# A change to a kernel

A Trainium2 kernel in raw Bass. Each change is traced through the code before it is run; then its result is given, and at the end why.

## The inputs

The reference program's inputs, by name, type and shape:

~~~text
x: float32 [4, 256, 256]
itok_BxS_13_99985: int32 [4, 256]
ctx_2048: float32 [4, 256, 256]
L0_attn_W_in: float32 [1344, 256]
L0_attn_conv_w: float32 [768, 4]
L0_attn_dt_bias: float32 [64]
L0_attn_A_log: float32 [64]
L0_attn_D: float32 [64]
L0_attn_norm_w: float32 [512]
L0_attn_W_out: float32 [256, 512]
L0_ffn_conv_w: float32 [256, 2]
L0_ffn_Wq: float32 [256, 128]
L0_ffn_Wk: float32 [256, 128]
L0_ffn_Wv: float32 [256, 256]
L0_ffn_Wg: float32 [256, 256]
L0_ffn_router_w: float32 [16, 16, 2]
L0_ffn_Wout: float32 [256, 256]
~~~

## The kernel

This version passes the check below. Parts that the changes do not touch are left out, as marked.

~~~python
from contextlib import ExitStack
import concourse.bass as bass
from concourse import mybir
ALU = mybir.AluOpType
ACT = mybir.ActivationFunctionType
F32 = mybir.dt.float32
I32 = mybir.dt.int32
BF16 = mybir.dt.bfloat16
AX_X = mybir.AxisListType.X
P = 128
B, L, D = 4, 256, 256
C = L // P
KD = D // P
HID, H, PH, N = 512, 64, 8, 128
MZ = HID // P
MX = (HID + 2 * N) // P
WIN = HID + MX * P + P
# ... lines 18 to 20 left out
QH, QK, QV = 16, 8, 16
DK, DV = 128, 256
PAIR_AT = [sum(B - d for d in range(lag)) for lag in range(B)]
# ... lines 24 to 27 left out
NS = len(SRC)
SEAM = NS + NL
NSLOT = SEAM + 1
CBM = [(0, 0)] + [x for x in SRC if x[0] > 0] + [(NL - 1, 1)]
NM = len(CBM)
USES = [NL, NL + 1]
NU = sum(USES)
NTERM = NU + C
def shape_constants():
# ... lines 37 to 55 left out
    ident = np.eye(P, dtype=np.float32)
# ... lines 57 to 62 left out
    sign = np.ones((P, 1), np.float32)
# ... lines 64 to 66 left out
def decoder_layer(nc, t, out):
    ctx = ExitStack()
    with ctx:
        def sb(name, shape, dt=F32):
            return ctx.enter_context(nc.sbuf_tensor(name, shape, dt))
        def sem(name):
            return ctx.enter_context(nc.semaphore(name))
        PS = ctx.enter_context(nc.psum_tensor("PS", [P, 8, 512], F32))
        x_all = sb("x_all", [P, C * B, D])
# ... lines 76 to 79 left out
        dt_bias = sb("dt_bias", [P, 1])
        a_log = sb("a_log", [P, 1])
        sign = sb("sign", [P, 1])
        ident = sb("ident_sb", [P, P])
# ... lines 84 to 93 left out
        mv = sb("mv", [P, B * C, 2])
        ve = sb("ve", [P, B * C])
        rs = sb("rs", [P, B * C])
        mhalf = sb("mhalf", [P, B * C])
        ones = sb("ones", [P, 1])
        avec = sb("avec", [P, 1])
# ... lines 100 to 102 left out
        dtok_all = sb("dtok_all", [P, B * C, P])
        ARENA = 28100
        arena = sb("arena", [P, ARENA])
        def places(region, at, *shapes):
            views = []
            for shape in shapes:
                size = 1
                for n in shape:
                    size *= n
                assert at + size <= region.shape[1]
                v = region[:, at:at + size]
                names = "abcde"[:len(shape)]
                if len(shape) > 1:
                    v = v.rearrange(f"p ({' '.join(names)}) -> p {' '.join(names)}",
                                    **dict(zip(names[1:], shape[1:])))
                views.append(v)
                at += size
            return views
        hT_all, acc, xc, dt_raw, sp1, sp2 = places(
            arena, 0, (KD, B * L), (MX, L), (MX, L), (B * L,), (B * L,), (B * L,))
        ex_all, src = places(arena, 0, (B, NSLOT, C, H), (C, NS, HID))
        CHUNKS = B * NSLOT * C * H + C * NS * HID
# ... lines 125 to 131 stand in the diff
         h3T_all, cacc, xc3, qk, ra, rb, vr, prod, pv, wl, eq, ind, th, cnt, sc, mu, var, rsh, nwt, osq) = places(
            arena, 0, (2, D), (E, KD, L), (2, 6), (2, 2), (2,), (2,), (2, 6), (2, 2), (2,), (2,),
            (C * B, DK), (C * B, DK), (C * B, DV), (C * B, DV), (C * B, QH), (DV,), (2, D), (KD, L), (KD, L),
            (C * (B + 1), KD, P), (2, KD, P), (2, KD, P), (2, 2 * DK), (2, 2 * DK), (2, 2 * DK), (2, DV),
            (C, NPAIR * DK), (C, NPAIR * DV), (C, NPAIR * QH), (C, NPAIR * QH), (C, B * QH), (C, B * QH),
            (C, B * QH), (C, B * QH), (C, B * QH), (C, B * QH), (C, B * QH), (C, B * QH), (C, B * DV))
        assert 2 * D + E * KD * L + 64 <= 2 * NSLOT * C * H
        pm, ogT = places(zT_all.rearrange("p m t -> p (m t)"), 0, (E, KD, L), (C, B, KD, P))
        oc, og = places(xs_all.rearrange("p i n -> p (i n)"), 0, (C, B * DV), (C, B * DV))
        OUT_BANKS = ((2, 7), (3, 4))
        def after(b, per, k):
            return per * (b + 1) + k
        def before(b, per, k):
            return per * b + k
        sems = {}
# ... lines 147 to 173 stand in the diff
        ex_sb = counted("ex_sb", 2)
        cbm_ready = counted("cbm_ready", 2)
        xsd_ready = counted("xsd_ready", 2)
        src0_ready = counted("src0_ready", 2)
        src1_ready = counted("src1_ready", 2)
        srcx_ready = counted("srcx_ready", 1)
        p_ps = counted("p_ps", NU)
        p_taken = counted("p_taken", NU)
        diag = counted("diag", 8)
        yT_ps = counted("yT_ps", 2)
        yz_ready = counted("yz_ready", 2)
        sq_ready = counted("sq_ready", 2)
        o1_ps = counted("o1_ps", 2)
# ... lines 187 to 189 left out
        masks_ready = sem("masks_ready")
# ... lines 191 to 201 left out
        set3 = sem("set3")
# ... lines 203 to 215 left out
        th_ready, prod0_ready, wl_ready, pv_pool, pv_far = (sem(n) for n in
            ("th_ready", "prod0_ready", "wl_ready", "pv_pool", "pv_far"))
        chain3 = sem("chain3")
        oc_ready, osq_ready, ocg_ready, og_ready = (sem(n) for n in
            ("oc_ready", "osq_ready", "ocg_ready", "og_ready"))
        ogT_ps, ogT_sb, o3_ps, out_ready = (sem(n) for n in ("ogT_ps", "ogT_sb", "o3_ps", "out_ready"))
        stored = sem("stored")
        def h3T_slot(j):
            return 2 * j + (j // (B // 2) if isinstance(j, int) else 0)
        def passes(eng, body):
            body(0, first=True, last=False)
            with eng.Fori(1, B - 1) as b:
                body(b, first=False, last=False)
            body(B - 1, first=False, last=True)
        def tok(ap, b):
            return ap[..., bass.ts(b, L)]
# ... lines 232 to 235 left out
        def levels_of(c):
            return [*range(NL)] if c == 0 else ["seam", *range(NL)]
        def terms(c):
            at = sum(USES[:c]) + c
            return [*range(at, at + USES[c] + 1)]
        block = ctx.enter_context(nc.Block())
        @block.sync
# ... lines 243 to 255 stand in the diff
            sp.dma_start(decay_m[:, :, :], t["decay_masks"].rearrange("p (s j) -> p s j", j=P)).then_inc(in_const, 16)
            sp.dma_start(cb_m[:, :, :], t["cb_masks"].rearrange("p (s j) -> p s j", j=P)).then_inc(in_const, 16)
            for c in range(C):
                sp.dma_start(ids[:, c * B * P:(c + 1) * B * P].rearrange("p (b t) -> p b t", b=B),
                             t["ids"][:, c * P:(c + 1) * P].partition_broadcast(P)).then_inc(in_ids, 16)
            sp.dma_start(ctxw[:, :, :, :], t["ctxT"].rearrange("e (k p) n -> p e k n", p=P)).then_inc(in_late, 16)
            sp.dma_start(w3[:, :, :], t["w3"].rearrange("(k p) n -> p k n", p=P)).then_inc(in_late, 16)
            sp.dma_start(conv3_w[:, :, :], t["conv3_w"].rearrange("(k p) w -> p k w", p=P)).then_inc(in_late, 16)
            sp.dma_start(rw[:, :, :, :], t["router_w"].partition_broadcast(P)).then_inc(in_late, 16)
            sp.dma_start(w_out3[:, :, :], t["w_out3"].rearrange("(k p) n -> p k n", p=P)).then_inc(in_late, 16)
            sp.dma_start(rot[:, :, :, :], t["rot"].rearrange("p (i s d) -> p i s d", i=C * B, s=2)).then_inc(in_late, 16)
            for c in range(C):
                for i in range(2):
                    sp.wait_ge(out_ready, 2 * c + i + 1)
                    slots = slice(c * B + 2 * i, c * B + 2 * i + 2)
                    sp.dma_start(out[2 * i:2 * i + 2, c * P:(c + 1) * P, :].rearrange("b p d -> p b d"),
                                 x_all[:, slots, :]).then_inc(stored, 16)
# ... lines 273 to 291 stand in the diff
                    pe.wait_ge(taps, before(b, 18, 6 * q + 6))
                    for m in range(2):
                        for k in range(KD):
                            col = HID + (2 * q + m) * P
# ... lines 296 to 321 stand in the diff
                mm.then_inc(tok_ps, 1)
            def in_projection(b, first, last):
# ... lines 324 to 339 stand in the diff
            pe.wait_ge(taps, after(B - 1, 18, 18))
            def exponents(b):
                pe.wait_ge(ex_sb, before(b, 2, 2))
                EX = PS[:, 0:4, :].rearrange("p a (s c h) -> p (a s) c h", c=C, h=H)
                for s in range(SEAM):
                    mm = pe.matmul(EX[:, s], decay_m[:, s, :], dtok_all[:, bass.ts(b, C), H:2 * H],
                                   start=True, stop=True)
                    if s == NS - 1:
                        mm.then_inc(ex_ps, 1)
                for c in range(C):
                    mm = pe.matmul(EX[:, SEAM, c], decay_m[:, SEAM + c, :], dtok_all[:, b * C + c, H:2 * H],
                                   start=True, stop=True)
                mm.then_inc(ex_ps, 1)
            def product(b, c, u, lv):
                if u < 2:
                    pe.wait_ge(p_taken, before(b, NU, NU))
# ... lines 356 to 376 left out
                mm.then_inc(p_ps, 1)
            def sum_terms(b, c):
                pe.wait_ge(p_taken, after(b, NU, sum(USES[:c + 1])))
                pe.wait_ge(diag, after(b, 8, 4 * c + 4))
                pe.wait_ge(yz_ready, after(b, C, c) if c else before(b, C, C))
# ... lines 382 to 386 left out
                mm.then_inc(yT_ps, 1)
            def project(b, c):
                pe.wait_ge(yz_ready, after(b, C, c + 1))
                pe.wait_ge(x1_ready, after(b, C, c) if c else before(b, C, C))
                for m in range(MZ):
                    pe.matmul(PS[:, 7, 0:D], yzT[:, c, m, :], w_out[:, m, :], start=(m == 0), stop=(m == MZ - 1))
            def square_sum(b, c):
                pe.wait_ge(sq_ready, after(b, C, c + 1))
                for m in range(MZ):
                    mm = pe.matmul(PS[:, 7, D:D + 1], sq[:, c, m, :], ones[:, :], start=(m == 0), stop=(m == MZ - 1))
                mm.then_inc(o1_ps, 1)
            def expert_transpose(j):
                pe.wait_ge(hm_ready, before(j, 1, 1))
# ... lines 400 to 405 left out
            def chunks(b, first, last):
                for c in range(C):
# ... lines 408 to 410 left out
                    for j, lv in enumerate(levels_of(c)):
# ... lines 412 to 421 left out
                        if last and c and j == 3:
                            pe.wait_ge(ex_sb, after(B - 1, 2, 2))
# ... lines 424 to 427 left out
            pe.wait_ge(in_late, 96)
            pe.wait_ge(p_taken, after(B - 1, NU, NU))
            def up(b, m):
                pe.wait_ge(hm_ready, after(b, 1, 1))
                pe.wait_ge(p_ready, before(b, 1, 1))
# ... lines 433 to 438 left out
            def down(b):
                pe.wait_ge(pm_ready, after(b, 1, 1))
                pe.wait_ge(pm_far_ready, after(b, 1, 1))
                pe.wait_ge(x2_ready, before(b, 1, 1))
# ... lines 443 to 448 left out
            def retention_transpose(b):
                pe.wait_ge(h3T_sb, before(b, 1, 1))
# ... lines 451 to 456 left out
            def retention_project(b):
                pe.wait_ge(xc3_ready, after(b, 1, 1))
                pe.wait_ge(pr_sb, before(b, 1, 1))
# ... lines 460 to 484 left out
            for c in range(C):
                pe.wait_ge(og_ready, c + 1)
                for i in range(2):
                    if c:
                        pe.wait_ge(ogT_sb, i + 1)
                    for b in range(2):
                        for k in range(KD):
                            col = (b * KD + k) * P
                            mm = pe.transpose(PS[:, i, col:col + P],
                                              og[:, c, 2 * i * DV + col:2 * i * DV + col + P], ident[:, :])
# ... lines 495 to 497 left out
                for i in range(2):
                    pe.wait_ge(ogT_sb, 2 * c + i + 1)
                    for b in range(2):
                        for k in range(KD):
                            mm = pe.matmul(PS[:, OUT_BANKS[c][i], b * D:(b + 1) * D], ogT[:, c, 2 * i + b, k, :],
                                           w_out3[:, k, :], start=(k == 0), stop=(k == KD - 1))
# ... lines 504 to 521 stand in the diff
                    act.wait_ge(in_w1, 32)
                    act.activation(xs_all[:, b * C + c, :], PS[:, 7 - c, :], ACT.Copy).then_inc(tok_sb, 1)
                act.wait_ge(tok_ps, after(b, 3, 3))
                act.wait_ge(in_w1, 32)
                act.activation(cb_all[:, b, :, :], PS[:, 5, 0:3 * P].rearrange("p (s i) -> p s i", i=P), ACT.Copy)\
                   .then_inc(tok_sb, 1)
            def in_projection(b, first, last):
                for q in range(MX // 2):
                    act.wait_ge(xbc_ps, after(b, 3, q + 1))
                    act.wait_ge(xc_ready, before(b, 3, q + 1))
                    for m in range(2):
                        ins = act.activation(acc[:, 2 * q + m, :], PS[:, 2 + q, m * L:(m + 1) * L], ACT.Identity,
                                             scale=conv_w[:, 2 * q + m, 3:4])
                    ins.then_inc(tap3, 1)
                if not first:
                    copy_by_token(b - 1)
                act.wait_ge(z_ps, after(b, 1, 1))
# ... lines 539 to 565 stand in the diff
                act.wait_ge(ex_ps, after(b, 2, 1))
                act.wait_ge(in_w1, 32)
                act.activation(ex[:, 0:NS], EX[:, 0:NS], ACT.Exp).then_inc(ex_sb, 1)
                act.wait_ge(ex_ps, after(b, 2, 2))
                act.wait_ge(in_w1, 32)
                act.activation(ex[:, NS:NSLOT], EX[:, NS:NSLOT], ACT.Exp).then_inc(ex_sb, 1)
            def squares(b, c):
                act.wait_ge(o1_ps, before(b, C, c + 1))
                act.wait_ge(yz_ready, after(b, C, c + 1))
                act.activation(sq[:, c, :, :], yzT[:, c, :, :], ACT.Square).then_inc(sq_ready, 1)
            def chunks(b, first, last):
                if not first:
# ... lines 578 to 585 left out
            def expert_silu(b):
                act.wait_ge(p_ready, before(b, 1, 1))
# ... lines 588 to 590 left out
            def retention_copy(j):
                act.wait_ge(h3T_ps, after(j, 1, 1))
                act.wait_ge(set3, 1)
                act.activation(h3T_all[:, bass.ds(h3T_slot(j) + 1, 2), :, :],
                               PS[:, 3, :].rearrange("p (i k t) -> p i k t", i=2, k=KD), ACT.Copy).then_inc(h3T_sb, 1)
            def retention_silu(j):
                act.wait_ge(pr_ps, before(j, 2, 2))
                act.wait_ge(conv3, after(j, 2, 2))
                act.activation(xc3[:, :, :, :], cacc[:, :, :, :], ACT.Silu).then_inc(xc3_ready, 1)
            def retention_parts(j):
                act.wait_ge(rot_ready, before(j, 2, 2))
# ... lines 602 to 607 left out
            def scores(c):
                act.wait_ge(dl_ready, after(2 * c + 1, 2, 2))
                act.activation(th[:, c, :], delta[:, c * B:(c + 1) * B, :].rearrange("p b h -> p (b h)"), ACT.Tanh,
                               scale=0.5).then_inc(th_ready, 1)
# ... lines 612 to 614 left out
            def copy_ogT(c):
                for i in range(2):
                    act.wait_ge(ogT_ps, 2 * c + i + 1)
                    act.activation(ogT[:, c, 2 * i:2 * i + 2, :, :].rearrange("p b k t -> p (b k t)"), PS[:, i, :],
                                   ACT.Copy).then_inc(ogT_sb, 1)
            def experts(b, first, last):
                if not first:
                    retention_copy(b - 1)
                    retention_silu(b - 1)
                expert_silu(b)
                if last:
                    scores(0)
                if not first:
# ... lines 628 to 635 stand in the diff
            head_squares(1)
            copy_ogT(1)
        @block.gpsimd
        def _(pool):
            for name in ("cbm_ready", "src0_ready", "rms_ready", "rs2_ready", "rs3_ready", "pm_far_ready",
                         "rot_parts", "rot_ready"):
                pool.sem_inc(*sems[name])
# ... lines 643 to 645 left out
            pool.tensor_tensor(rs[:, :], ve[:, :], mhalf[:, :], ALU.pow).then_inc(rstd_ready, 1)
            pool.wait_ge(in_ids, 32)
# ... lines 648 to 651 left out
            pool.tensor_scalar(mask[:, 0, :], ge[:, 0, :], -1.0, 1.0, ALU.mult, ALU.add)
# ... lines 653 to 656 left out
            pool.wait_ge(in_const, 32)
            pool.wait_ge(tok_sb, after(B - 1, 3, 3))
            def prepare(b, c):
                pool.wait_ge(p_taken, before(b, NU, sum(USES[:c + 1])))
                pool.wait_ge(in_const, 32)
# ... lines 662 to 666 left out
                pool.wait_ge(ex_sb, after(b, 2, 1))
                pool.wait_ge(xsd_ready, after(b, C, c + 1))
                pool.wait_ge(in_const, 32)
                n0 = sum(lv == 0 for lv, _ in SRC)
                for s in range(n0):
                    ins = pool.tensor_tensor(heads(src[:, c, s, :]), heads(xsd[:, c, :]),
                                             over_head(ex_all[:, b, s, c, :]), ALU.mult)
                ins.then_inc(src0_ready, 1)
# ... lines 675 to 695 left out
            def mask_products(j):
                pool.wait_ge(y2_ps, before(j, 1, 1))
                pool.wait_ge(p_ready, after(j, 1, 1))
                pool.wait_ge(in_const, 32)
                for e in range(E // 2, E):
                    ins = pool.tensor_tensor(pm[:, e, :, :], p[:, :, :],
                                             mask[:, e, bass.ts(j, L)].unsqueeze(1).broadcast_to([P, KD, L]), ALU.mult)
                ins.then_inc(pm_far_ready, 1)
            def rotate(j):
# ... lines 705 to 709 left out
                pool.wait_ge(in_const, 32)
# ... lines 711 to 716 left out
                pool.wait_ge(in_const, 32)
# ... lines 718 to 726 left out
            def far_values(c):
                pool.wait_ge(wl_ready, c + 1)
                for lag in (B - 1, B - 2):
                    at, n = PAIR_AT[lag], B - lag
# ... lines 731 to 736 left out
                pool.tensor_tensor(pv[:, c, near:near + DV], pv[:, c, near:near + DV], pv[:, c, far:far + DV], ALU.add)\
                    .then_inc(pv_far, 1)
# ... lines 739 to 743 left out
            def experts(b, first, last):
# ... lines 745 to 753 left out
                if not first:
# ... lines 755 to 759 left out
            own_position(1)
            far_values(1)
            gated(1)
        @block.vector
        def _(dve):
            for name in ("h_ready", "taps", "xsd_ready", "src1_ready", "srcx_ready", "diag", "p_taken",
                         "yz_ready", "ms_ready", "x1_ready", "ln2", "h2_ready", "hm_ready", "p_ready", "pm_ready",
# ... lines 767 to 774 stand in the diff
                ins = dve.bn_aggr(mv[:, i, :], st[:, i, :])
            ins.then_inc(v_setup, 1)
# ... lines 777 to 789 stand in the diff
                    dve.wait_ge(tap3, after(b, 3, q + 1))
                    for tap in range(1, 4):
                        for m in range(2):
                            n = 6 * q + 2 * (tap - 1) + m
                            if tap > 1:
                                dve.wait_ge(taps, after(b, 18, n - 1))
# ... lines 796 to 810 stand in the diff
            dve.wait_ge(masks_ready, 1)
            dve.wait_ge(dtok_sb, 1)
            FIRST_LEVEL = sum(lv == 0 for lv, _ in SRC)
            def dt_xs(b, c):
                i = b * C + c
                dve.wait_ge(src0_ready, before(b, C, c + 1))
                dve.tensor_tensor(heads(xsd[:, c, :]), heads(xs_all[:, i, :]), over_head(dtok_all[:, i, 0:H]),
                                  ALU.mult).then_inc(xsd_ready, 1)
            def decayed(b, c, slots):
                dve.wait_ge(xsd_ready, after(b, C, c + 1))
                dve.wait_ge(ex_sb, after(b, 2, 1))
                for s in slots:
                    ins = dve.tensor_tensor(heads(src[:, c, s, :]), heads(xsd[:, c, :]),
                                            over_head(ex_all[:, b, s, c, :]), ALU.mult)
                    if s == NS - 1:
                        ins.then_inc(src1_ready, 1)
            def decayed_to_end(b):
                dve.wait_ge(xsd_ready, after(b, C, 1))
                dve.wait_ge(ex_sb, after(b, 2, 2))
                dve.tensor_tensor(heads(srcx), heads(xsd[:, 0, :]), over_head(ex_all[:, b, SEAM, 0, :]),
                                  ALU.mult).then_inc(srcx_ready, 1)
            def own_factor(b, c):
                dve.tensor_tensor(junk, cb_all[:, b, c, :], ident[:, :], ALU.mult).then_inc(diag, 1)
                dve.wait_ge(diag, after(b, 8, 4 * c + 1))
                dve.tensor_reduce(cbd[:, c:c + 1], junk, AX_X, ALU.add).then_inc(diag, 1)
                dve.wait_ge(diag, after(b, 8, 4 * c + 2))
                dve.scalar_tensor_tensor(coefd[:, c, :], dtok_all[:, b * C + c, 0:H], cbd[:, c:c + 1], d_bc[:, :],
                                         ALU.mult, ALU.add).then_inc(diag, 1)
            def own_term(b, c):
                dve.wait_ge(yT_ps, before(b, C, c + 1))
# ... lines 841 to 843 left out
            def take(b, c, j, lv):
                u = sum(USES[:c]) + j
                slot = SEAM if lv == "seam" else NS + lv
                dve.wait_ge(ex_sb, after(b, 2, 2))
                dve.wait_ge(p_ps, after(b, NU, u + 1))
                dve.tensor_tensor(heads(term[:, terms(c)[1 + j], :]), heads(PS[:, 4 + u % 2, :]),
                                  over_head(ex_all[:, b, slot, c, :]), ALU.mult).then_inc(p_taken, 1)
            def gate(b, c):
                dve.wait_ge(o1_ps, before(b, C, c + 1))
                dve.wait_ge(yT_ps, after(b, C, c + 1))
                dve.tensor_tensor(yzT[:, c, :, :], PS[:, 6, :].rearrange("p (m t) -> p m t", m=MZ),
                                  zT_all[:, :, bass.ds((b * C + c) * P, P)], ALU.mult).then_inc(yz_ready, 1)
            def mean_square(b, c):
                dve.wait_ge(o1_ps, after(b, C, c + 1))
                dve.tensor_scalar(ms[:, c:c + 1], PS[:, 7, D:D + 1], 1.0 / HID, EPS, ALU.mult, ALU.add)\
                    .then_inc(ms_ready, 1)
            def residual(b, c):
                i = b + c * B
                dve.wait_ge(rms_ready, after(b, C, c + 1))
                dve.scalar_tensor_tensor(x_all[:, i, :], PS[:, 7, 0:D], rms[:, c:c + 1], x_all[:, i, :],
                                         ALU.mult, ALU.add).then_inc(x1_ready, 1)
            def statistics(b, chain, stats, moments, v_eps):
                for c in range(C):
                    dve.bn_stats(stats[:, c, :], x_all[:, b * C + c, :]).then_inc(chain, 1)
# ... lines 868 to 872 left out
                dve.tensor_tensor(v_eps[:, :], moments[:, :, 1], v_eps[:, :], ALU.add).then_inc(chain, 1)
            def normalise(b, rstd_done, moments, rstd, done, dst):
                dve.wait_ge(rstd_done, after(b, 1, 1))
                for c in range(C):
                    ins = dve.tensor_scalar(dst[:, c, :], x_all[:, b * C + c, :], moments[:, c, 0:1], rstd[:, c:c + 1],
                                            ALU.subtract, ALU.mult)
                ins.then_inc(done, 1)
            def mask_tokens(b):
                dve.wait_ge(h2T_ps, after(b, 1, 1))
                for e in range(E):
                    ins = dve.tensor_tensor(hm[:, e, :, :], PS[:, 0, :].rearrange("p (k t) -> p k t", k=KD),
                                            mask[:, e, bass.ts(b, L)].unsqueeze(1).broadcast_to([P, KD, L]), ALU.mult)
                ins.then_inc(hm_ready, 1)
# ... lines 886 to 928 left out
            def gate_up(b):
                dve.wait_ge(pm_far_ready, before(b, 1, 1))
# ... lines 931 to 933 left out
                dve.wait_ge(y2_ps, before(b, 1, 1))
                dve.wait_ge(p_ready, after(b, 1, 1))
                for e in range(E // 2):
                    ins = dve.tensor_tensor(pm[:, e, :, :], p[:, :, :],
                                            mask[:, e, bass.ts(b, L)].unsqueeze(1).broadcast_to([P, KD, L]), ALU.mult)
                ins.then_inc(pm_ready, 1)
            def expert_residual(b):
                dve.wait_ge(y2_ps, after(b, 1, 1))
                dve.tensor_tensor(x_all[:, bass.ts(b, C), :], PS[:, 2, :].rearrange("p (c n) -> p c n", c=C),
                                  x_all[:, bass.ts(b, C), :], ALU.add).then_inc(x2_ready, 1)
            def convolve(j):
                dve.wait_ge(h3T_sb, after(j, 1, 1))
                for k in range(KD):
                    ins = dve.tensor_scalar(cacc[:, :, k, :], h3T_all[:, bass.ds(h3T_slot(j), 2), k, :],
                                            conv3_w[:, k, 0:1], None, ALU.mult)
                ins.then_inc(conv3, 1)
                dve.wait_ge(conv3, after(j, 2, 1))
                for k in range(KD):
                    ins = dve.scalar_tensor_tensor(cacc[:, :, k, :], h3T_all[:, bass.ds(h3T_slot(j) + 1, 2), k, :],
                                                   conv3_w[:, k, 1:2], cacc[:, :, k, :], ALU.mult, ALU.add)
                ins.then_inc(conv3, 1)
            def route(j):
# ... lines 956 to 959 left out
                dve.tensor_reduce(delta[:, bass.ds(2 * j, 2), :], vr.rearrange("p i (h d) -> p i h d", d=QV), AX_X,
                                  ALU.add).then_inc(dl_ready, 1)
            n_links = [0]
            def link(ins):
                n_links[0] += 1
                ins.then_inc(chain3, 1)
                dve.wait_ge(chain3, n_links[0])
            def by_head(ap, width):
                return ap.rearrange("p (h d) -> p h d", d=width)
            def by_slot(ap, width):
                return ap.rearrange("p b (h d) -> p (b h) d", d=width)
            def over(ap, n, width):
                return ap.unsqueeze(2).broadcast_to([P, n, width])
            def pair_weights(c):
                s0 = c * B
# ... lines 975 to 977 left out
                for lag in range(1, B):
                    at, n = PAIR_AT[lag], B - lag
# ... lines 980 to 982 left out
                for lag in range(1, B):
                    at, n = PAIR_AT[lag], B - lag
# ... lines 985 to 987 left out
                scale = float(QK) ** -0.5
                dve.wait_ge(th_ready, c + 1)
                link(dve.scalar_tensor_tensor(th[:, c, :], th[:, c, :], -1.0, th[:, c, :], ALU.mult, ALU.max))
                link(dve.tensor_scalar(th[:, c, :], th[:, c, :], 0.5 * scale, 0.5 * scale, ALU.mult, ALU.add))
                link(dve.tensor_tensor(sc[:, c, :], sc[:, c, :], th[:, c, :], ALU.mult))
                dve.wait_ge(rot_ready, after(2 * c + 1, 2, 2))
                for lag in range(1, B):
                    at, n = PAIR_AT[lag], B - lag
                    ins = dve.tensor_tensor(prod[:, c, at * DK:(at + n) * DK].rearrange("p (b n) -> p b n", b=n),
                                            q_all[:, s0 + lag:s0 + B, :], k_all[:, s0:s0 + n, :], ALU.mult)
                link(ins)
                own = B * QH
                dve.tensor_reduce(wl[:, c, own:], by_head(prod[:, c, B * DK:], QK), AX_X, ALU.add)
                dve.wait_ge(prod0_ready, c + 1)
                link(dve.tensor_reduce(wl[:, c, 0:own], by_head(prod[:, c, 0:B * DK], QK), AX_X, ALU.add))
                link(dve.tensor_tensor(wl[:, c, own:], wl[:, c, own:], eq[:, c, own:], ALU.mult))
                for lag in reversed(range(B)):
                    at, n = PAIR_AT[lag], B - lag
                    ins = dve.tensor_tensor(wl[:, c, at * QH:(at + n) * QH], wl[:, c, at * QH:(at + n) * QH],
# ... lines 1007 to 1026 stand in the diff
                dve.scalar_tensor_tensor(by_head(oc[:, c, :], QV), over(mu[:, c, :], B * QH, QV), -1.0 / QV, o,
                                         ALU.mult, ALU.add).then_inc(oc_ready, 1)
            def scale_heads(c):
                v, r, w = var[:, c, :], rsh[:, c, :], nwt[:, c, :]
                dve.wait_ge(osq_ready, c + 1)
                link(dve.tensor_reduce(v, by_head(osq[:, c, :], QV), AX_X, ALU.add))
                link(dve.tensor_scalar(v, v, 1.0 / QV, EPS, ALU.mult, ALU.add))
                link(dve.tensor_scalar(r.bitcast(I32), v.bitcast(I32), -0.5, float(0x5F3759DF), ALU.mult, ALU.add))
                for _ in range(3):
                    link(dve.scalar_tensor_tensor(w, r, -0.5, r, ALU.mult, ALU.mult))
                    link(dve.tensor_tensor(w, w, v, ALU.mult))
                    link(dve.scalar_tensor_tensor(r, w, 1.5, r, ALU.add, ALU.mult))
                dve.wait_ge(ocg_ready, c + 1)
                dve.tensor_tensor(by_head(og[:, c, :], QV), by_head(og[:, c, :], QV), over(r, B * QH, QV),
                                  ALU.mult).then_inc(og_ready, 1)
            def retention_residual(c):
                for i in range(2):
                    dve.wait_ge(o3_ps, 2 * c + i + 1)
                    rows = x_all[:, c * B + 2 * i:c * B + 2 * i + 2, :]
                    dve.tensor_tensor(rows, PS[:, OUT_BANKS[c][i], :].rearrange("p (b n) -> p b n", n=D), rows,
                                      ALU.add).then_inc(out_ready, 1)
            def experts(b, first, last):
                if not first:
# ... lines 1050 to 1052 left out
                    statistics(b + 1, ln2, st2, mv2, ve2)
                if not first:
                    normalise(b - 1, rs3_ready, mv3, rs3, h3_ready, h3)
                if not last:
                    normalise(b + 1, rs2_ready, mv2, rs2, h2_ready, h2)
                if not first:
                    convolve(b - 1)
# ... lines 1060 to 1066 stand in the diff
                    route(b - 1)
                expert_residual(b)
            dve.wait_ge(x1_ready, after(B - 1, C, C))
            dve.wait_ge(in_late, 96)
            for c in range(C):
                dve.memset(h3T_all[:, c * (B + 1), :, :], 0.0)
            dve.tensor_tensor(rwd.rearrange("p (h d) -> p h d", h=QH), rw[:, :, :, 1], rw[:, :, :, 0],
                              ALU.subtract).then_inc(set3, 1)
            dve.wait_ge(set3, 1)
# ... lines 1076 to 1088 stand in the diff
            retention_residual(1)
_INS = {
    "x": (B, L, D), "w_in": (D, WIN), "conv_w": (MX * P, 4), "dt_bias": (P, 1), "a_log": (P, 1), "d": (H,),
    "norm_w": (HID,), "w_out": (HID, D), "ids": (B, L), "ctxT": (E, D, D), "w3": (D, 2 * DK + 2 * DV),
    "conv3_w": (D, 2), "router_w": (QH, QV, 2), "w_out3": (D, D),
}
def kernel(x, itok_BxS_13_99985, ctx_2048, L0_attn_W_in, L0_attn_conv_w, L0_attn_dt_bias, L0_attn_A_log, L0_attn_D,
# ... lines 1096 to 1100 left out
    w_in = np.asarray(L0_attn_W_in).T
    dt_bias = np.asarray(L0_attn_dt_bias)
    a_log = np.asarray(L0_attn_A_log)
    arrays = {
        "x": x, "w_in": np.concatenate([w_in, w_in[:, -H:]], 1), "conv_w": L0_attn_conv_w,
# ... lines 1106 to 1122 left out
~~~

## The check

Each version is built for the chip and then run in the instruction-level simulator with its race detector on. The run must end, and the outputs must be finite and agree with the reference within bounds. A version can fail by a data race, a semaphore race, a deadlock, NaN or inf, wrong values, a read of memory that it has not written, or a refusal by the build. The simulator fills memory that was never written with NaN and refuses most reads of bytes that still belong to an earlier tile.

## Change 1, to the kernel above

~~~diff
--- before.py
+++ after.py
@@ -125,7 +125,7 @@
         cbm, xsd, srcx, coefd, yzT, sq, junk, cbd, ms, rms, term = places(
             arena, CHUNKS, (C, NM + 1, P), (C, HID), (HID,), (C, H), (C, MZ, P), (C, MZ, P),
             (P,), (C,), (C,), (C,), (NTERM, HID))
-        h_sb, ids_f, ge_f, w_in = places(arena, CHUNKS, (C, D), (B * L,), (3, B * L // 2), (KD, WIN))
+        h_sb, ids_f, ge_f, w_in = places(arena, CHUNKS, (2, C, D), (B * L,), (3, B * L // 2), (KD, WIN))
         ids = ids_f.bitcast(I32)
         ge = ge_f.bitcast(BF16)
         (h2, hm, st2, mv2, ve2, rs2, st3, mv3, ve3, rs3, q_all, k_all, v_all, g_all, delta, rwd, h3, sg, p,
@@ -147,27 +147,27 @@
         def counted(name, per):
             sems[name] = (sem(name), per)
             return sems[name][0]
-        in_x, in_w1, in_small, in_const, in_ids, in_late = (sem(n) for n in
-            ("in_x", "in_w1", "in_small", "in_const", "in_ids", "in_late"))
+        in_x = [sem(f"in_x{c}") for c in range(C)]
+        in_ident, in_dt, in_w1, in_small, in_const, in_ids, in_late = (sem(n) for n in
+            ("in_ident", "in_dt", "in_w1", "in_small", "in_const", "in_ids", "in_late"))
         v_setup = sem("v_setup")
         pool_setup = sem("pool_setup")
         w_out_ready = sem("w_out_ready")
         var_ready, rstd_ready = sem("var_ready"), sem("rstd_ready")
-        h_ready = counted("h_ready", 1)
-        hT_ps = counted("hT_ps", 1)
-        hT_sb = counted("hT_sb", 1)
+        h_ready = counted("h_ready", 2)
+        hT_ps = counted("hT_ps", 2)
+        hT_sb = counted("hT_sb", 2)
         xbc_ps = counted("xbc_ps", 3)
         z_ps = counted("z_ps", 1)
-        dt_ps = counted("dt_ps", 1)
         tap3 = counted("tap3", 3)
         taps = counted("taps", 18)
         z_sb = counted("z_sb", 1)
-        dt_sb = counted("dt_sb", 1)
         xc_ready = counted("xc_ready", 3)
         tok_ps = counted("tok_ps", 3)
         tok_sb = counted("tok_sb", 3)
         sp_act = sem("sp_act")
         sp_dve = sem("sp_dve")
+        dt_ps = sem("dt_ps")
         dtT_ready = sem("dtT_ready")
         dtok_ps, dtok_sb = sem("dtok_ps"), sem("dtok_sb")
         ex_ps = counted("ex_ps", 2)
@@ -243,13 +243,15 @@
         def _(sp):
             for c in range(C):
                 sp.dma_start(x_all[:, c * B:(c + 1) * B, :], t["x"][:, c * P:(c + 1) * P, :].rearrange("b p d -> p b d"))\
-                    .then_inc(in_x, 16)
-            sp.dma_start(ident[:, :], t["ident"]).then_inc(in_x, 16)
-            sp.dma_start(w_in[:, :, :], t["w_in"].rearrange("(k p) n -> p k n", p=P)).then_inc(in_w1, 16)
+                    .then_inc(in_x[c], 16)
+            sp.dma_start(ident[:, :], t["ident"]).then_inc(in_ident, 16)
+            w_in_dram = t["w_in"].rearrange("(k p) n -> p k n", p=P)
+            sp.dma_start(w_in[:, :, WIN - P:], w_in_dram[:, :, WIN - P:]).then_inc(in_dt, 16)
+            sp.dma_start(dt_bias[:, :], t["dt_bias"]).then_inc(in_dt, 16)
+            sp.dma_start(a_log[:, :], t["a_log"]).then_inc(in_dt, 16)
+            sp.dma_start(sign[:, :], t["sign"]).then_inc(in_dt, 16)
+            sp.dma_start(w_in[:, :, 0:WIN - P], w_in_dram[:, :, 0:WIN - P]).then_inc(in_w1, 16)
             sp.dma_start(conv_w[:, :, :], t["conv_w"].rearrange("(m p) k -> p m k", p=P)).then_inc(in_w1, 16)
-            sp.dma_start(dt_bias[:, :], t["dt_bias"]).then_inc(in_small, 16)
-            sp.dma_start(a_log[:, :], t["a_log"]).then_inc(in_small, 16)
-            sp.dma_start(sign[:, :], t["sign"]).then_inc(in_small, 16)
             sp.dma_start(norm_w[:, :], t["norm_w"].rearrange("(m p) -> p m", p=P), allow_slow_non_contiguous=True).then_inc(in_small, 16)
             sp.dma_start(d_bc[:, :], t["d"].partition_broadcast(P)).then_inc(in_small, 16)
             sp.dma_start(w_out[:, :, :], t["w_out"].rearrange("(m p) n -> p m n", p=P)).then_inc(in_small, 16)
@@ -273,19 +275,26 @@
             sp.wait_ge(stored, 16 * 2 * C)
         @block.tensor
         def _(pe):
-            for name in ("hT_ps", "xbc_ps", "z_ps", "dt_ps", "tok_ps", "ex_ps", "p_ps", "yT_ps", "o1_ps",
+            for name in ("hT_ps", "xbc_ps", "z_ps", "tok_ps", "ex_ps", "p_ps", "yT_ps", "o1_ps",
                          "h2T_ps", "s_ps", "y2_ps", "h3T_ps", "pr_ps"):
                 pe.sem_inc(*sems[name])
-            pe.wait_ge(in_x, 48)
-            with pe.Fori(0, B) as b:
-                pe.wait_ge(hT_sb, before(b, 1, 1))
-                pe.wait_ge(h_ready, after(b, 1, 1))
-                for c in range(C):
-                    for k in range(KD):
-                        mm = pe.transpose(PS[:, 6, k * L + c * P:k * L + (c + 1) * P],
-                                          h_sb[:, c, k * P:(k + 1) * P], ident[:, :])
-                mm.then_inc(hT_ps, 1)
-            pe.wait_ge(hT_sb, after(B - 1, 1, 1))
+            pe.wait_ge(in_ident, 16)
+            with pe.Fori(0, B // 2) as pair:
+                for i in range(2):
+                    pe.wait_ge(hT_sb, before(pair, 2, i + 1))
+                    pe.wait_ge(h_ready, after(pair, 2, i + 1))
+                    for c in range(C):
+                        for k in range(KD):
+                            mm = pe.transpose(PS[:, 6 + i, k * L + c * P:k * L + (c + 1) * P],
+                                              h_sb[:, i, c, k * P:(k + 1) * P], ident[:, :])
+                    mm.then_inc(hT_ps, 1)
+            pe.wait_ge(in_dt, 64)
+            for i in range(2):
+                pe.wait_ge(hT_sb, after(i, 2, 2))
+                for k in range(KD):
+                    mm = pe.matmul(PS[:, i, :], w_in[:, k, WIN - P:WIN], hT_all[:, k, i * 2 * L:(i + 1) * 2 * L],
+                                   start=(k == 0), stop=(k == KD - 1))
+                mm.then_inc(dt_ps, 1)
             pe.wait_ge(in_w1, 32)
             def xbc_product(b):
                 for q in range(MX // 2):
@@ -296,26 +305,21 @@
                             mm = pe.matmul(PS[:, 2 + q, m * L:(m + 1) * L], w_in[:, k, col:col + P],
                                            hT_all[:, k, bass.ts(b, L)], start=(k == 0), stop=(k == KD - 1))
                     mm.then_inc(xbc_ps, 1)
-            def z_dt_product(b):
+            def z_product(b):
                 pe.wait_ge(z_sb, before(b, 1, 1))
                 for m in range(MZ):
                     for k in range(KD):
                         mm = pe.matmul(PS[:, m // 2, (m % 2) * L:(m % 2 + 1) * L], w_in[:, k, m * P:(m + 1) * P],
                                        hT_all[:, k, bass.ts(b, L)], start=(k == 0), stop=(k == KD - 1))
                 mm.then_inc(z_ps, 1)
-                pe.wait_ge(tok_sb, before(b, 3, 3))
-                for k in range(KD):
-                    mm = pe.matmul(PS[:, 5, 0:L], w_in[:, k, WIN - P:WIN], hT_all[:, k, bass.ts(b, L)],
-                                   start=(k == 0), stop=(k == KD - 1))
-                mm.then_inc(dt_ps, 1)
             def by_token(b):
                 pe.wait_ge(tok_sb, before(b, 3, 3))
+                pe.wait_ge(dtok_sb, 1)
                 for c in range(C):
                     pe.wait_ge(xc_ready, after(b, 3, 2 + c))
                     for m in range(MZ):
                         mm = pe.transpose(PS[:, 7 - c, m * P:(m + 1) * P], xc[:, m, c * P:(c + 1) * P], ident[:, :])
                     mm.then_inc(tok_ps, 1)
-                pe.wait_ge(dt_sb, after(b, 1, 1))
                 for s, (cj, ci) in enumerate(((0, 0), (1, 1), (0, 1))):
                     mm = pe.matmul(PS[:, 5, s * P:(s + 1) * P], xc[:, MZ, cj * P:(cj + 1) * P],
                                    xc[:, MZ + 1, ci * P:(ci + 1) * P], start=True, stop=True)
@@ -324,16 +328,18 @@
                 xbc_product(b)
                 if not first:
                     by_token(b - 1)
-                z_dt_product(b)
+                else:
+                    pe.wait_ge(sp_act, 2)
+                    pe.wait_ge(sp_dve, 2)
+                z_product(b)
+                if first:
+                    pe.wait_ge(dtT_ready, 1)
+                    for i in range(B * C):
+                        mm = pe.transpose(PS[:, 6 + i // 4, (i % 4) * P:(i % 4 + 1) * P],
+                                          dt_raw[:, i * P:(i + 1) * P], ident[:, :])
+                    mm.then_inc(dtok_ps, 1)
             passes(pe, in_projection)
             by_token(B - 1)
-            pe.wait_ge(tok_sb, after(B - 1, 3, 3))
-            pe.wait_ge(dtT_ready, 1)
-            for i in range(B * C):
-                mm = pe.transpose(PS[:, 6 + i // 4, (i % 4) * P:(i % 4 + 1) * P],
-                                  dt_raw[:, i * P:(i + 1) * P], ident[:, :])
-            mm.then_inc(dtok_ps, 1)
-            pe.wait_ge(dtok_sb, 1)
             pe.wait_ge(in_const, 32)
             pe.wait_ge(w_out_ready, 1)
             pe.wait_ge(z_sb, after(B - 1, 1, 1))
@@ -504,18 +510,29 @@
                     mm.then_inc(o3_ps, 1)
         @block.scalar
         def _(act):
-            for name in ("hT_sb", "tap3", "z_sb", "dt_sb", "xc_ready", "tok_sb", "ex_sb", "sq_ready",
+            for name in ("hT_sb", "tap3", "z_sb", "xc_ready", "tok_sb", "ex_sb", "sq_ready",
                          "sg_ready", "h3T_sb", "xc3_ready", "pr_sb"):
                 act.sem_inc(*sems[name])
+            act.preload_act_table_set("natural_log_exp_and_others")
+            act.wait_ge(in_ident, 16)
+            with act.Fori(0, B // 2) as pair:
+                for i in range(2):
+                    act.wait_ge(hT_ps, after(pair, 2, i + 1))
+                    act.wait_ge(in_ident, 16)
+                    act.activation(hT_all[:, :, bass.ds((2 * pair + i) * L, L)],
+                                   PS[:, 6 + i, :].rearrange("p (k t) -> p k t", k=KD), ACT.Copy).then_inc(hT_sb, 1)
+            act.wait_ge(in_dt, 64)
+            for i in range(2):
+                act.wait_ge(dt_ps, i + 1)
+                act.activation(sp1[:, i * 2 * L:(i + 1) * 2 * L], PS[:, i, :], ACT.Abs, bias=dt_bias[:, :])\
+                    .then_inc(sp_act, 1)
+            act.wait_ge(sp_act, 2)
+            act.activation(sp2[:, :], sp1[:, :], ACT.Exp, scale=-1.0).then_inc(sp_act, 1)
+            act.activation(avec[:, :], a_log[:, :], ACT.Exp).then_inc(sp_act, 1)
+            act.wait_ge(sp_act, 3)
+            act.activation(sp1[:, :], sp2[:, :], ACT.Ln, bias=1.0).then_inc(sp_act, 1)
             act.preload_act_table_set("silu_and_others")
-            act.wait_ge(in_x, 48)
-            with act.Fori(0, B) as b:
-                act.wait_ge(hT_ps, after(b, 1, 1))
-                act.wait_ge(in_x, 48)
-                act.activation(tok(hT_all[:, :, :], b), PS[:, 6, :].rearrange("p (k t) -> p k t", k=KD), ACT.Copy)\
-                   .then_inc(hT_sb, 1)
             act.wait_ge(in_w1, 32)
-            act.wait_ge(in_small, 96)
             def copy_by_token(b):
                 for c in range(C):
                     act.wait_ge(tok_ps, after(b, 3, c + 1))
@@ -539,27 +556,18 @@
                 act.wait_ge(in_w1, 32)
                 act.activation(tok(zT_all[:, :, :], b), PS[:, 0:2, :].rearrange("p a (m t) -> p (a m) t", t=L),
                                ACT.Silu).then_inc(z_sb, 1)
-                act.wait_ge(dt_ps, after(b, 1, 1))
-                act.wait_ge(in_w1, 32)
-                act.activation(tok(dt_raw[:, :], b), PS[:, 5, 0:L], ACT.Copy).then_inc(dt_sb, 1)
                 act.wait_ge(tok_ps, before(b, 3, 3))
                 for q in range(MX // 2):
                     act.wait_ge(taps, after(b, 18, 6 * q + 6))
                     act.activation(xc[:, 2 * q:2 * q + 2, :], acc[:, 2 * q:2 * q + 2, :], ACT.Silu)\
                        .then_inc(xc_ready, 1)
+                if first:
+                    act.wait_ge(dtok_ps, 1)
+                    act.activation(dtok_all[:, :, :], PS[:, 6:8, :].rearrange("p a (s h) -> p (a s) h", h=P), ACT.Copy)\
+                       .then_inc(dtok_sb, 1)
             passes(act, in_projection)
             copy_by_token(B - 1)
             act.preload_act_table_set("natural_log_exp_and_others")
-            act.wait_ge(dt_sb, after(B - 1, 1, 1))
-            act.activation(sp1[:, :], dt_raw[:, :], ACT.Abs, bias=dt_bias[:, :]).then_inc(sp_act, 1)
-            act.wait_ge(sp_act, 1)
-            act.activation(sp2[:, :], sp1[:, :], ACT.Exp, scale=-1.0).then_inc(sp_act, 1)
-            act.activation(avec[:, :], a_log[:, :], ACT.Exp).then_inc(sp_act, 1)
-            act.wait_ge(sp_act, 2)
-            act.activation(sp1[:, :], sp2[:, :], ACT.Ln, bias=1.0).then_inc(sp_act, 1)
-            act.wait_ge(dtok_ps, 1)
-            act.activation(dtok_all[:, :, :], PS[:, 6:8, :].rearrange("p a (s h) -> p (a s) h", h=P), ACT.Copy)\
-               .then_inc(dtok_sb, 1)
             EX = PS[:, 0:4, :].rearrange("p a (s c h) -> p (a s) (c h)", c=C, h=H)
             def decays(b):
                 ex = ex_all[:, b, :, :, :].rearrange("p s c h -> p s (c h)")
@@ -628,8 +636,8 @@
                     retention_parts(b - 1)
             passes(act, experts)
             retention_copy(B - 1)
+            retention_silu(B - 1)
             head_squares(0)
-            retention_silu(B - 1)
             retention_parts(B - 1)
             scores(1)
             copy_ogT(0)
@@ -767,8 +775,8 @@
                          "x2_ready", "ln3", "h3_ready", "conv3", "dl_ready"):
                 dve.sem_inc(*sems[name])
             dve.memset(ones[:, :], 1.0)
-            dve.wait_ge(in_x, 48)
             for i in range(B * C):
+                dve.wait_ge(in_x[i // B], 16)
                 dve.bn_stats(st[:, i, :], x_all[:, i, :]).then_inc(v_setup, 1)
             for i in range(B * C):
                 dve.wait_ge(v_setup, i + 1)
@@ -777,13 +785,26 @@
             dve.wait_ge(v_setup, B * C + 1)
             dve.tensor_scalar(ve[:, :], mv[:, :, 1], EPS, None, ALU.add).then_inc(var_ready, 1)
             dve.wait_ge(rstd_ready, 1)
-            with dve.Fori(0, B) as b:
-                dve.wait_ge(hT_ps, before(b, 1, 1))
-                for c in range(C):
-                    i = b + c * B
-                    ins = dve.tensor_scalar(h_sb[:, c, :], x_all[:, i, :], mv[:, i, 0:1], rs[:, bass.ds(i, 1)],
-                                            ALU.subtract, ALU.mult)
-                ins.then_inc(h_ready, 1)
+            with dve.Fori(0, B // 2) as pair:
+                for i in range(2):
+                    dve.wait_ge(hT_ps, before(pair, 2, i + 1))
+                    for c in range(C):
+                        x = 2 * pair + (i + c * B)
+                        ins = dve.tensor_scalar(h_sb[:, i, c, :], x_all[:, x, :], mv[:, x, 0:1], rs[:, bass.ds(x, 1)],
+                                                ALU.subtract, ALU.mult)
+                    ins.then_inc(h_ready, 1)
+            dve.wait_ge(in_dt, 64)
+            for i in range(2):
+                dve.wait_ge(dt_ps, i + 1)
+                dve.wait_ge(sp_act, i + 1)
+                dve.tensor_scalar(dt_raw[:, i * 2 * L:(i + 1) * 2 * L], PS[:, i, :], dt_bias[:, :], 0.0,
+                                  ALU.add, ALU.max).then_inc(sp_dve, 1)
+            dve.wait_ge(sp_act, 5)
+            dve.tensor_tensor(avec[:, :], avec[:, :], sign[:, :], ALU.mult).then_inc(sp_dve, 1)
+            dve.wait_ge(sp_dve, 3)
+            dve.tensor_tensor(dt_raw[:, :], dt_raw[:, :], sp1[:, :], ALU.add).then_inc(sp_dve, 1)
+            dve.wait_ge(sp_dve, 4)
+            dve.tensor_scalar(dt_raw[:, :], dt_raw[:, :], avec[:, :], None, ALU.mult).then_inc(dtT_ready, 1)
             dve.wait_ge(in_w1, 32)
             with dve.Fori(0, B) as b:
                 for q in range(MX // 2):
@@ -796,15 +817,7 @@
                             dve.scalar_tensor_tensor(acc[:, 2 * q + m, tap:], PS[:, 2 + q, m * L:(m + 1) * L - tap],
                                                      conv_w[:, 2 * q + m, 3 - tap:4 - tap], acc[:, 2 * q + m, tap:],
                                                      ALU.mult, ALU.add).then_inc(taps, 1)
-            dve.wait_ge(sp_act, 1)
-            dve.wait_ge(dt_sb, after(B - 1, 1, 1))
-            dve.tensor_scalar(dt_raw[:, :], dt_raw[:, :], dt_bias[:, :], 0.0, ALU.add, ALU.max).then_inc(v_setup, 1)
-            dve.wait_ge(sp_act, 4)
-            dve.tensor_tensor(avec[:, :], avec[:, :], sign[:, :], ALU.mult).then_inc(v_setup, 1)
-            dve.wait_ge(v_setup, B * C + 3)
-            dve.tensor_tensor(dt_raw[:, :], dt_raw[:, :], sp1[:, :], ALU.add).then_inc(v_setup, 1)
-            dve.wait_ge(v_setup, B * C + 4)
-            dve.tensor_scalar(dt_raw[:, :], dt_raw[:, :], avec[:, :], None, ALU.mult).then_inc(dtT_ready, 1)
+            dve.wait_ge(in_small, 48)
             for m in range(MZ):
                 ins = dve.tensor_scalar(w_out[:, m, :], w_out[:, m, :], norm_w[:, m:m + 1], None, ALU.mult)
             ins.then_inc(w_out_ready, 1)
@@ -1007,20 +1020,17 @@
                                             sc[:, c, lag * QH:], ALU.mult)
                 ins.then_inc(wl_ready, 1)
                 dve.wait_ge(wl_ready, c + 1)
-            def weighted_values(c):
-                s0 = c * B
-                for lag in range(B - 2):
-                    at, n = PAIR_AT[lag], B - lag
-                    ins = dve.tensor_tensor(by_head(pv[:, c, at * DV:(at + n) * DV], QV),
-                                            by_slot(v_all[:, s0:s0 + n, :], QV),
-                                            over(wl[:, c, at * QH:(at + n) * QH], n * QH, QV), ALU.mult)
-                link(ins)
-                for lag in range(1, B - 1):
-                    at, n = PAIR_AT[lag], B - lag
-                    if lag == B - 2:
-                        dve.wait_ge(pv_far, c + 1)
-                    link(dve.tensor_tensor(pv[:, c, lag * DV:B * DV], pv[:, c, lag * DV:B * DV],
-                                           pv[:, c, at * DV:(at + n) * DV], ALU.add))
+            def weigh(c, lag):
+                s0, at, n = c * B, PAIR_AT[lag], B - lag
+                link(dve.tensor_tensor(by_head(pv[:, c, at * DV:(at + n) * DV], QV),
+                                       by_slot(v_all[:, s0:s0 + n, :], QV),
+                                       over(wl[:, c, at * QH:(at + n) * QH], n * QH, QV), ALU.mult))
+            def sum_values(c, lag):
+                at, n = PAIR_AT[lag], B - lag
+                if lag == B - 2:
+                    dve.wait_ge(pv_far, c + 1)
+                link(dve.tensor_tensor(pv[:, c, lag * DV:B * DV], pv[:, c, lag * DV:B * DV],
+                                       pv[:, c, at * DV:(at + n) * DV], ALU.add))
             def centre(c):
                 o = by_head(pv[:, c, 0:B * DV], QV)
                 link(dve.tensor_reduce(mu[:, c, :], o, AX_X, ALU.add))
@@ -1060,7 +1070,6 @@
                 gate_up(b)
                 if last:
                     pair_weights(0)
-                    weighted_values(0)
                 if not last:
                     mask_tokens(b + 1)
                 if not first:
@@ -1076,13 +1085,20 @@
             passes(dve, experts)
             dve.wait_ge(x2_ready, after(B - 1, 1, 1))
             statistics(B - 1, ln3, st3, mv3, ve3)
+            weigh(0, 0)
             normalise(B - 1, rs3_ready, mv3, rs3, h3_ready, h3)
+            weigh(0, 1)
+            sum_values(0, 1)
+            convolve(B - 1)
+            sum_values(0, 2)
             centre(0)
-            convolve(B - 1)
             scale_heads(0)
             route(B - 1)
             pair_weights(1)
-            weighted_values(1)
+            weigh(1, 0)
+            weigh(1, 1)
+            sum_values(1, 1)
+            sum_values(1, 2)
             centre(1)
             retention_residual(0)
             scale_heads(1)
~~~

### Trace

1. The diff, hunk by hunk.
 - `h_sb` grows to `(2, C, D)`, so ids, ge and w_in move up 512 words in the arena.
 - `in_x` splits per c. `in_ident` and `in_dt` are new. `h_ready`, `hT_ps` and `hT_sb` become 2 per trip, `dt_sb` goes, and `dt_ps` becomes plain.
 - DMAs are regrouped, and w_in is loaded in two pieces.
 - PE: transposes alternate banks 6 and 7. The dt product moves forward into banks 0 and 1. The dt transposes move into the first pass, and the wait on all of `tok_sb` goes.
 - ACT: softplus moves to the front, and the `dtok_all` copy moves into the first pass.
 - DVE: the dt arithmetic moves before the taps, under `sp_dve`, with a new `in_small` wait of 48.
 - Tail: ACT's `retention_silu(B - 1)` comes before `head_squares(0)`. `weighted_values` splits into `weigh` and `sum_values`, spread among other DVE work.

2. Does the arena still hold everything? The early group is 1024 + 1024 + 1536 + 2·1408 = 6400 words past CHUNKS. The cbm group starts at the same place. Without cbm it is 1024 + 512 + 128 + 1024 + 1024 + 128 + 6 = 3846, plus (2·NL + 3)·512. `j == 3` in the level loop implies NL ≥ 3, so that group is at least 8454 words. The larger one already fits 28100.

3. DMA counts. `in_dt` has w_in's tail, dt_bias, a_log and sign: 64, as waited. `in_w1` has w_in's rest and conv_w: 32. `in_small` keeps norm_w, d_bc and w_out: 48. `in_x[i // B]` matches slots c*B to c*B+B-1, and ident has its own 16. No printed wait still asks for 96 on `in_small`.

4. Transpose loop, with semaphores starting at 2.
 - DVE at pair 0 waits hT_ps for 1 and 2, both met, and raises h_ready to 3 and 4. PE waits for 3 and 4, writes banks 6 and 7, and hT_ps goes to 3 and 4. ACT copies, and hT_sb goes to 3 and 4.
 - At pair 1, DVE's wait for hT_ps 3 protects h_sb half 0, and PE's wait for hT_sb 3 protects bank 6.
 - The slot is x = 2·pair + i + 4c, and the destination is (2·pair + i)·L. Both agree with batch b = 2·pair + i. Every half and bank is released before reuse.

5. The dt product. For i = 0 PE waits hT_sb 4, so columns 0 to 511 exist; for i = 1 it waits for 6. Each output is 512 fp32, one bank. ACT's Abs waits `dt_ps, i + 1`. DVE waits the same and also `sp_act, i + 1`, so the two never read one bank together. PE's z product reuses banks 0 and 1 only after `sp_act` 2 and `sp_dve` 2.

6. Softplus counts. Abs gives sp_act 1 and 2, Exp 3, avec 4, Ln 5. Ln overwrites sp1 after waiting for 3, by which time Exp has read it (ScalarE is strict FIFO, as the Trainium skill's page on PSUM states). DVE waits for 5 before touching avec or sp1. sp_dve runs 1, 2, then avec 3, then the add 4, with waits for 3 and 4 between, then dtT_ready. `sign` was covered by in_dt 64.

7. Can the first pass block? PE does xbc(0), waits for sp_act and sp_dve, does z(0), waits for dtT_ready, then transposes into banks 6 and 7. DVE reaches dtT_ready before its tap loop and needs only dt_ps and sp_act. ACT reaches sp_act 5 before its pass. ACT then waits for taps and only at the end for dtok_ps; taps need tap3, which it has issued. No cycle. Banks 6 and 7 were drained (hT_sb 6), and `by_token` waits `dtok_sb` before rewriting them.

8. The removed `dt_sb` wait protected bank 5. The dt product no longer goes there. `by_token` still waits tok_sb for the previous cb copy.

9. The removed PE wait on tok_sb after(B-1). Exponents write banks 0 to 3, freed by the z_sb and taps waits. Banks 5 to 7 may still be being copied by ACT. The products need src, which is built after ex_sb; ACT raises that only after `copy_by_token(B - 1)`. The src waits inside `product` are left out, but the data dependency requires them.

10. dtok_sb used to mean that all the by-token copies were done; now it arrives in pass 0. Does DVE's `dt_xs(0, c)` read xs_all too soon? DVE has passed its wait on tap3 for b = 3. ACT issued those after `copy_by_token(0)` and `copy_by_token(1)`, in FIFO order, so xs_all and cb_all for b = 0 are written. Later batches follow `decayed`, which waits on ex_sb, after all copies.

11. The same early start lets DVE write the cbm group while PE may still be in z(3), reading w_in columns 0 to 511. Those lie at 3584–4095 and 4992–5503 past CHUNKS.
 - xsd lies at 256·(NM + 1), 1024 long. The 28100 bound gives 1536(NS + NL) + 256·NM ≤ 21950. `2 * D + E * KD * L + 64` makes NSLOT at least 11 if E is 4. NM around 7 is the likely value, and it puts xsd at 2048–3071, inside ge. ge's users are presumably finished by masks_ready.
 - xsd reaches w_in only for NM > 9.

12. With NM = 7, coefd would be at 3584–3711, on z columns, and junk at 5760, on xbc columns that DVE's taps show to be finished. A coefd write by `own_factor(0, 0)` is safe if it follows an ex_sb wait, as `decayed` and `take` have. ex_sb follows all of PE's w_in reads through tok_ps. The DVE chunk order is left out, so this stays possible, not shown. cbm is written by Pool after `tok_sb, after(B - 1, 3, 3)`, which is safe.

13. ex_all and src overlie hT_all, xc and dt_raw. ACT writes ex after ex_ps and the last tok_ps, so all PE reads there are over.

14. w_out scaling formerly relied on ACT's in_small wait through sp_act. The new `dve.wait_ge(in_small, 48)` replaces it, and it covers d_bc too.

15. Tail. Lags 0 and 1 are weighed, then sums run over lags 1 and 2, with `pv_far` before lag 2; that is the old arithmetic. Every step goes through `link`. Pool's far_values(0) waits for wl_ready, raised in the last experts pass. DVE then does convolve(3) before centre(0); ACT does silu(3), waiting on conv3, then head_squares(0), waiting on oc_ready: the same order on both queues. scale_heads(0) waits on osq, which follows. cacc's rewrite by convolve(3) follows h3T_sb from the copy issued after silu(2). No cycle shows.

16. Operands: Abs reads PSUM with a [P,1] bias, and DVE takes one PSUM input. Abs, Exp and Ln run under the natural-log set as before, with silu reloaded before the passes.

17. Weighing. No certain fault appears. The riskiest access is DVE's early write of xsd and coefd over the retired ge and w_in areas. For xsd, the layout and masks_ready close it; for coefd, an ex_sb wait in unprinted order must. The forecast is a pass, with a data race there as the main alternative.

Verdict before the run: it passes the check (chance of passing: 71 in 100).

### Result

The version passed the check.

## Why change 1 passed

A near version failed with a data race:

~~~text
PsumBankConflict: PSUM bank conflict (core 0): Activation READ(PS) and the earlier DVE READ(PS) both use PSUM bank 0, partitions 0-31, and nothing orders them: the earlier instruction is DVE instruction #27 and engine Activation is only synchronized with DVE instructions through #26.
[cut]
~~~

From that version to this one:

~~~diff
--- before.py
+++ after.py
@@ -797,4 +797,5 @@
             for i in range(2):
                 dve.wait_ge(dt_ps, i + 1)
+                dve.wait_ge(sp_act, i + 1)
                 dve.tensor_scalar(dt_raw[:, i * 2 * L:(i + 1) * 2 * L], PS[:, i, :], dt_bias[:, :], 0.0,
                                   ALU.add, ALU.max).then_inc(sp_dve, 1)
~~~

The dt product in banks 0 and 1 now has two readers. ACT runs `act.activation(sp1[:, i * 2 * L:(i + 1) * 2 * L], PS[:, i, :], ACT.Abs, ...)` and DVE runs `dve.tensor_scalar(dt_raw[...], PS[:, i, :], ...)`, and both wait for `dt_ps, i + 1`. That wait orders each of them after PE but not against the other. `dve.wait_ge(sp_act, i + 1)` supplies the missing order. `sp_act` is a plain semaphore starting at 0, and the two Abs are its first two increments. Value 1 therefore means that bank 0 has been read and value 2 that bank 1 has; the two Exp and the Ln come only after them.

The near version lacks just this line. Its message names an Activation read and a DVE read of PS in bank 0 with nothing ordering them; the pair is likely Abs and `tensor_scalar` at i = 0, since the added line restores exactly that order. Nothing is written by either access. The rule comes from the message and from the Trainium skill's PSUM page, which agree: two engines on one bank and quadrant collide, read against read included.

On a chip. No chip run of this version is shown, and a pass in the simulator leaves that open.

The trace in hindsight. Step 5 decided it: it names both waits and says the two engines "never read one bank together", which is the near version's fault.

Step 7 is false in "needs only dt_ps and sp_act": DVE also waits for `in_dt` 64 and its own `sp_dve` 3 and 4. None of these closes a cycle.

Steps 11 and 12 rested on a guessed NM of 7, and step 12 on the unprinted DVE chunk order. Step 9 leaned on waits left out of `product`, and step 15 on the unprinted body of `head_squares`. The pass settles these doubts for the simulator: no race on `coefd` or `xsd` and no deadlock were reported. Step 17 ranked those writes as riskiest, while the run shows the shared bank read to be the tight place.

To carry over. When a change lets ScalarE and VectorE both read one PSUM bank and quadrant after the same producer wait, check that one of them is also ordered after the other's completion, because two engines' reads of one bank and quadrant collide too.
